# A change to a kernel

A Trainium2 kernel in Tile for eight cores. Each change is traced through the code before it is run; then its result is given, and at the end why.

## The inputs

From the reference program:

~~~python
kernel_name = 'mk_flamingo_gated_d1_seqx_r4_e62d9c'
~~~

The reference program's inputs, by name, type and shape, before any split over the cores:

~~~text
x: bfloat16 [32, 128, 256]
ctx_1024: bfloat16 [32, 128, 256]
g_xattn: bfloat16 [1]
g_ffn: bfloat16 [1]
L0_xattn_Wt: bfloat16 [128, 128]
L0_xattn_Wp: bfloat16 [128, 128]
L0_xattn_Wg: bfloat16 [128, 128]
L0_xattn_Wz: bfloat16 [8, 16, 16]
L0_xattn_gamma: bfloat16 [128]
L0_xattn_beta: bfloat16 [128]
L0_ffn_Wq: bfloat16 [512, 256]
L0_ffn_keys: bfloat16 [4, 128, 2, 64]
L0_ffn_down_embed: bfloat16 [4096, 256]
L0_ffn_up_embed: bfloat16 [4096, 256]
L0_ffn_Wg: bfloat16 [1024, 256]
L0_ffn_Wu: bfloat16 [1024, 256]
L0_ffn_Wd: bfloat16 [256, 1024]
~~~

## The kernel

This version passes the check below.

~~~python
import concourse.bass as bass
from concourse import mybir
BF = mybir.dt.bfloat16
F32 = mybir.dt.float32
U32 = mybir.dt.uint32
U16 = mybir.dt.uint16
ALU = mybir.AluOpType
AF = mybir.ActivationFunctionType
AX = mybir.AxisListType
PSUM = bass.MemoryType.PSUM
P = 128
NB = 4
D = 256
NIX = 32
EPS = 1e-5
ORDER = """
S.1.0 H.1 a.0 Y a.0 S.1.1 a.0 a.0 I.1 D.0.0 a.0 H.0 a.0 a.0 M.0.0 z a.1 s.0.0 z I.8 z D.0.1 z a.1 e.0.0 z a.1 D.0.2 z
a.1 s.0.1 z a.1 D.0.3 a.1 s.0.2 a.1 a.1 M.0.1 h s.0.3 a.1 h M.0.2 e.0.1 a.1 h M.0.3 e.0.2 a.1 h M.0.4 a.1 e.0.3 h a.1
h h M.0.5 e.0.4 a.1 M.0.6 n.0 h e.0.5 N.0 a.1 M.0.7 h e.0.6 a.1 h a.1 T.0 S.0.1 h t.0 h a.1 h D.0.4 e.0.7 a.0 H.2 n.1
a.0 a.0 D.0.5 s.0.4 a.0 a.0 N.1 D.0.6 a.0 s.0.5 a.0 a.0 H.3 T.1 a.0 s.0.6 D.0.7 a.0 t.1 a.0 a.0 D.0.8 a.0 s.0.7 E a.0
a.0 a.0 S.3.0 a.0 s.0.8 a.0 a.0 S.3.1 a.0 a.0 i.3.0 a.0 a.1 S.2.0 a.0 q.0 i.3.1 M.1.0 a.1 b.0 Q.0 a.1 M.1.1 b.0 e.1.0
a.1 e.1.1 b.0 b.0 b.0 i.2.0 b.0 b.0 g.1.0.G b.0 a.1 b.0 a.1 M.1.2 b.0 a.1 b.0 a.1 M.1.3 b.0 e.1.2 g.0.0.V g.0.1.G
M.1.4 b.0 e.1.3 M.1.5 b.0 e.1.4 o.0.G M.1.6 e.1.5 M.1.7 e.1.6 D.0.9 e.1.7 D.0.10 s.0.9 a.1 g.1.1.G a.1 a.1 G.0.0 a.2
q.1 a.1 s.0.10 D.0.11 a.2 v.0.0.0 b.1 g.0.2.G D.0.12 g.0.3.V v.0.0.1 b.1 D.0.13 s.0.11 a.2 F.0.m s.0.12 b.1 a.2 a.2
s.0.13 a.2 a.2 a.3 Q.1 D.0.14 a.3 v.0.0.2 b.1 D.0.15 b.1 v.0.0.3 b.1 b.1 b.1 S.2.1 a.3 s.0.14 b.1 a.3 G.0.1 b.1 a.3
i.2.1 b.1 D.1.0 a.3 v.0.1.0 b.1 a.2 b.1 v.0.1.1 s.0.15 b.1 o.1.G v.0.1.2 D.1.1 v.0.1.3 D.1.2 s.1.0 s.1.1 D.1.3 a.2
w.0.1.G s.1.2 a.2 G.1.0 a.2 s.1.3 a.2 a.2 D.1.4 a.2 v.1.0.0 a.2 D.1.5 a.3 v.1.0.1 a.2 a.3 D.1.6 a.2 v.1.0.2 w.0.0.G
a.3 F.0.1 v.1.0.3 a.2 a.3 a.2 a.3 s.1.4 a.2 a.3 G.1.1 s.1.5 a.2 a.2 a.3 s.1.6 D.1.7 a.2 a.3 w.0.3.G a.2 v.1.1.0 a.3
F.0.0 a.2 a.3 v.1.1.1 a.2 a.2 a.3 v.1.1.2 D.1.8 a.2 a.2 a.3 v.1.1.3 a.2 D.1.9 a.3 q.2 b.2 s.1.7 w.1.0.G F.0.3 a.3 b.2
Q.2 s.1.8 a.3 b.2 s.1.9 D.1.10 b.2 b.2 b.2 b.2 D.1.11 b.2 s.1.10 a.3 b.2 w.1.1.G a.3 D.1.12 b.2 a.3 s.1.11 b.2 a.3
D.1.13 b.2 s.1.12 a.3 b.2 D.1.14 s.1.13 b.2 D.1.15 s.1.14 o.2.G F.1.1 s.1.15 F.1.0 a.3 a.3 a.3 q.3 w.0.2.V w.1.2.G
G.2.0 Q.3 a.3 F.0.2 v.2.0.0 g.1.2.V b.3 v.2.0.1 b.3 F.1.m v.2.0.2 w.1.3.G v.2.0.3 f.0.V b.3 b.3 G.2.1 b.3 b.3 b.3 b.3
F.1.2 v.2.1.0 b.3 b.3 b.3 v.2.1.1 g.1.3.G b.3 F.1.3 v.2.1.2 b.3 v.2.1.3 A.0 b.3 L f.1.A w.2.3.G o.3.V F.2.m w.2.2.V
w.2.0.V G.3.0 w.2.1.G F.2.3 d.0.3 v.3.0.0 v.3.0.1 b.3 F.2.2 v.3.0.2 A.1 m.0.1 G.3.1 m.0.0 m.0.2 F.2.1 v.3.1.0 d.1.2
v.3.1.1 m.1.0 F.2.0 d.1.3 m.1.1 f.2.V U.0 A.2 U.1
""".split()
OPEN = min(ORDER.index(e) for e in ORDER if e == "G.0.0" or e.startswith("F.0"))
def input_shard_spec():
    s = (("core_a", "core_b", "hbm"), None, None)
    return {"x": s, "ctx_1024": s}
def kernel(tc, ins, outs):
    nc = tc.nc
    out = outs[0]
    V, S, T, G = nc.vector, nc.scalar, nc.tensor, nc.gpsimd
    RG = [list(range(8))]
    ET = mybir.EngineType
    order = {ET.PE, ET.Activation, ET.DVE, ET.Pool}
    with tc.manual_schedule(engines=order), tc.tile_pool(name="const", bufs=1) as cp, tc.tile_pool(name="work", bufs=2) as wp:
        hp_cm = tc.tile_pool(name="head", bufs=1)
        hp = hp_cm.__enter__()
        xr = ins["x"].rearrange("b c d -> c b d")
        cr = ins["ctx_1024"].rearrange("b c d -> c b d")
        xt = [cp.tile([P, 2, D], BF, name="xt%d" % i) for i in range(2)]
        ct = [cp.tile([P, 2, D], BF, name="ct%d" % i) for i in range(2)]
        wx = cp.tile([P, 3, P], BF, name="wx")
        wz = cp.tile([P, 16], BF, name="wz")
        gam = cp.tile([P, 4], BF, name="gam")
        nc.sync.dma_start(out=xt[0][:], in_=xr[:, 0:2])
        S.dma_start(out=wz[:], in_=ins["L0_xattn_Wz"].rearrange("g o c -> (g o) c"))
        nc.sync.dma_start(out=ct[0][:], in_=cr[:, 0:2])
        S.dma_start(out=wx[:, 0, :], in_=ins["L0_xattn_Wt"][:, :])
        nc.sync.dma_start(out=wx[:, 1, :], in_=ins["L0_xattn_Wp"][:, :])
        S.dma_start(out=wx[:, 2, :], in_=ins["L0_xattn_Wg"][:, :])
        nc.sync.dma_start(out=xt[1][:], in_=xr[:, 2:4])
        nc.sync.dma_start(out=ct[1][:], in_=cr[:, 2:4])
        keysT = cp.tile([P, 512], BF, name="keysT")
        wq = cp.tile([P, 4, D], BF, name="wq")
        for p in range(2):
            nc.sync.dma_start(
                out=wq[p * 64:(p + 1) * 64],
                in_=ins["L0_ffn_Wq"][p * 256:(p + 1) * 256, :].rearrange("(h n) d -> n h d", h=4),
            )
        nc.sync.dma_start_transpose(out=keysT[:], in_=ins["L0_ffn_keys"].rearrange("h k p n -> (h k) (p n)"))
        dnT = [cp.tile([P, 2, 2048], BF, name="dnT%d" % q) for q in range(2)]
        for q in range(2):
            nc.sync.dma_start_transpose(out=dnT[q][:], in_=ins["L0_ffn_down_embed"][q * 2048:(q + 1) * 2048, :])
        wgfT = cp.tile([P, 2, 1024], BF, name="wgfT")
        wufT = cp.tile([P, 2, 1024], BF, name="wufT")
        nc.sync.dma_start_transpose(out=wgfT[:], in_=ins["L0_ffn_Wg"][:, :])
        nc.sync.dma_start_transpose(out=wufT[:], in_=ins["L0_ffn_Wu"][:, :])
        wdT = cp.tile([P, 8, D], BF, name="wdT")
        nc.sync.dma_start_transpose(out=wdT[:], in_=ins["L0_ffn_Wd"][:, :])
        up = cp.tile([P, NIX, D], BF, name="up")
        nc.sync.dma_start(out=up[:], in_=ins["L0_ffn_up_embed"].rearrange("(a p) d -> p a d", p=P))
        mhalf = cp.tile([P, 2], F32, name="mhalf")
        ones = cp.tile([P, P], BF, name="ones")
        one = cp.tile([P, 1], F32, name="one")
        G.memset(one[:], 1.0)
        spun = cp.tile([P, 256], BF, name="spun")
        warm = cp.tile([P, 1], F32, name="warm")
        ident = cp.tile([P, P], BF, name="ident")
        gm = cp.tile([P, 8, 16], BF, name="gm")
        V.memset(spun[:], 0.0)
        V.memset(mhalf[:], -0.5)
        S.activation(warm[:], mhalf[:, 0:1], AF.Silu)
        G.memset(ones[:], 1.0)
        G.affine_select(out=ident[:], in_=ones[:], pattern=[[-1, P]], compare_op=ALU.is_equal, fill=0.0,
                        base=0, channel_multiplier=1)
        G.affine_select(out=gm[:], in_=ones[:].rearrange("p (a b) -> p a b", b=16), pattern=[[-16, 8], [0, 16]],
                        compare_op=ALU.is_ge, fill=0.0, base=0, channel_multiplier=1)
        G.affine_select(out=gm[:], in_=gm[:], pattern=[[16, 8], [0, 16]],
                        compare_op=ALU.is_ge, fill=0.0, base=15, channel_multiplier=-1)
        for c, n in ((2, "g_xattn"), (3, "g_ffn")):
            G.dma_start(out=gam[:, c:c + 1], in_=ins[n].rearrange("(o c) -> o c", o=1).to_broadcast([P, 1]))
        for c, n in ((0, "gamma"), (1, "beta")):
            G.dma_start(out=gam[:, c:c + 1], in_=ins["L0_xattn_" + n].rearrange("(c o) -> c o", o=1))
        gm16 = cp.tile([P, P], F32, name="gm16")
        gth = cp.tile([P, 2], F32, name="gth")
        tgg = cp.tile([P, 2], F32, name="tgg")
        hnc = [cp.tile([P, D], F32, name="hnc%d" % b) for b in range(NB)]
        hnT = [cp.tile([P, 2, 2 * P], BF, name="hnT%d" % i) for i in range(2)]
        AT = cp.tile([P, 2, 1024], BF, name="AT")
        sil = [cp.tile([P, NIX, 2 * P], BF, name="sil%d" % i) for i in range(2)]
        aT = [cp.tile([P, 8, 2 * P], BF, name="aT%d" % i) for i in range(2)]
        mine = [cp.tile([P, D], BF, name="mine%d" % b) for b in range(3)]
        every = [cp.tile([P, 8, D], BF, name="every%d" % b) for b in range(NB)]
        last_m = [cp.tile([P, P], BF, name="last_m%d" % c) for c in range(2)]
        with tc.tile_pool(name="psm", bufs=3, space=PSUM) as pm:
            pw_cm = tc.tile_pool(name="ps1", bufs=1, space=PSUM)
            ps = pw_cm.__enter__()
            wxT = cp.tile([P, 2, P], BF, name="wxT")
            w2T = cp.tile([P, P], BF, name="w2T")
            def fold_pg():
                ptr = pm.tile([P, 2, P], BF, name="mm")
                for i in range(2):
                    T.transpose(ptr[:, i, :], wx[:, 1 + i, :], ident[:])
                S.activation(wxT[:], ptr[:], AF.Copy)
            wzbT = cp.tile([P, P], BF, name="wzbT")
            def fold_z():
                wzbd = cp.tile([P, 8, 16], BF, name="wzbd")
                V.tensor_tensor(out=wzbd[:], in0=gm[:], in1=wz[:].unsqueeze(1).to_broadcast([P, 8, 16]), op=ALU.mult)
                ptr2 = pm.tile([P, P], BF, name="mm")
                T.transpose(ptr2[:], wzbd[:].rearrange("p a b -> p (a b)"), ident[:])
                V.tensor_copy(wzbT[:], ptr2[:])
            def fold_t():
                pw2 = pm.tile([P, P], F32, name="mm")
                T.matmul(pw2[:], lhsT=wx[:, 0, :], rhs=wzbT[:], start=True, stop=True)
                V.tensor_copy(w2T[:], pw2[:])
            class Pair:
                def __init__(self, hf):
                    self.hf, self.x2, self.c2, self.hn = hf, xt[hf], ct[hf], [None, None]
                def new(self, shape, name, dt=F32):
                    t = hp.tile(shape, dt, name="%s_%d" % (name, self.hf))
                    setattr(self, name, t)
                    return t
                def rsqrt(self, name, var):
                    ve = self.new([P, 2], "ve" + name)
                    V.tensor_scalar(ve[:], var, EPS, None, op0=ALU.add)
                    G.tensor_tensor(out=self.new([P, 2], name)[:], in0=ve[:], in1=mhalf[:], op=ALU.pow)
                def x_stats(self):
                    st, mv = self.new([P, 2, 6], "st"), self.new([P, 2, 2], "mv")
                    for i in range(2):
                        V.bn_stats(st[:, i, :], self.x2[:, i, :])
                    for i in range(2):
                        V.bn_aggr(mv[:, i, :], st[:, i, :])
                    self.rsqrt("rs", mv[:, :, 1])
                def x_shift(self):
                    V.scalar_tensor_tensor(out=self.new([P, 2], "nb")[:], in0=self.mv[:, :, 0], scalar=-1.0, in1=self.rs[:],
                                           op0=ALU.mult, op1=ALU.mult)
                def x_norm(self, i):
                    if i == 0:
                        self.new([P, 2, D], "xn", BF)
                    S.activation(self.xn[:, i, :], self.x2[:, i, :], AF.Identity, bias=self.nb[:, i:i + 1], scale=self.rs[:, i:i + 1])
                def p_mm(self):
                    self.pp = ps.tile([P, 2, D], F32, name="pp")
                    T.matmul(self.pp[:], lhsT=wxT[:, 0, :], rhs=self.xn[:], start=True, stop=True)
                def g_mm0(self):
                    self.pg = ps.tile([P, 2, D], F32, name="pg")
                    T.matmul(self.pg[:], lhsT=wxT[:, 1, :], rhs=self.c2[:], start=True, stop=True)
                def g_mm1(self):
                    S.activation(self.new([P, 2, D], "gsb")[:], self.pg[:], AF.Copy)
                def y_mm(self):
                    self.py = ps.tile([P, 2, D], F32, name="py%d" % self.hf)
                    T.matmul(self.py[:], lhsT=w2T[:], rhs=self.c2[:], start=True, stop=True)
                def zt_(self):
                    zt = self.new([P, 2, D], "z")
                    S.activation(zt[:], self.c2[:], AF.Copy, scale=gth[:, 0:1])
                def z_(self):
                    G.tensor_tensor(out=self.z[:], in0=self.z[:], in1=self.x2[:], op=ALU.add)
                def y_stats(self):
                    self.new([P, 2, 3], "sp"), self.new([P, 2, 6], "sty"), self.new([P, 2, 2], "mvy")
                    for i in range(2):
                        V.bn_stats(self.sty[:, i, :], self.py[:, i, :])
                def att(self, i):
                    sp, mvy = self.sp, self.mvy
                    V.bn_aggr(mvy[:, i, :], self.sty[:, i, :])
                    jk = wp.tile([P, D], BF, name="jk")
                    V.scalar_tensor_tensor(out=jk[:], in0=self.pp[:, i, :], scalar=2.0, in1=self.gsb[:, i, :],
                                           op0=ALU.mult, op1=ALU.mult, accum_out=sp[:, i, 0:1])
                    V.tensor_copy(sp[:, i, 1:2], mvy[:, i, 0:1])
                    V.scalar_tensor_tensor(out=sp[:, i, 2:3], in0=mvy[:, i, 0:1], scalar=mvy[:, i, 0:1], in1=mvy[:, i, 1:2],
                                           op0=ALU.mult, op1=ALU.add)
                def sums(self):
                    self.pgs = pm.tile([P, 2, 3], F32, name="mm")
                    T.matmul(self.pgs[:], lhsT=gm16[:], rhs=self.sp[:], start=True, stop=True)
                def a_var(self):
                    g, t1, t2 = self.pgs, self.new([P, 2], "t1"), self.new([P, 2], "t2")
                    gs = self.new([P, 2, 3], "gs")
                    V.tensor_copy(gs[:], g[:])
                    yield
                    V.tensor_tensor(out=t1[:], in0=gs[:, :, 1], in1=gs[:, :, 1], op=ALU.mult)
                    yield
                    V.tensor_tensor(out=t2[:], in0=gs[:, :, 0], in1=gs[:, :, 0], op=ALU.mult)
                    yield
                    V.tensor_tensor(out=t1[:], in0=gs[:, :, 2], in1=t1[:], op=ALU.subtract)
                    yield
                    V.tensor_tensor(out=t2[:], in0=t1[:], in1=t2[:], op=ALU.mult)
                    yield
                    ve = self.new([P, 2], "verv")
                    V.tensor_scalar(ve[:], t2[:], EPS, None, op0=ALU.add)
                    yield
                    G.tensor_tensor(out=self.new([P, 2], "rv")[:], in0=ve[:], in1=mhalf[:], op=ALU.pow)
                    yield
                def h_(self):
                    sc, cb = self.new([P, 2], "sc"), self.new([P, 2], "cb")
                    sth, mvh = self.new([P, 2, 6], "sth"), self.new([P, 2, 2], "mvh")
                    ve, self.rs2, self.nb2 = self.new([P, 2], "veh"), self.new([P, 2], "rs2"), self.new([P, 2], "nb2")
                    V.scalar_tensor_tensor(out=sc[:], in0=self.gs[:, :, 0], scalar=tgg[:, 0:1], in1=self.rv[:], op0=ALU.mult, op1=ALU.mult)
                    yield
                    for i in range(2):
                        b = 2 * self.hf + i
                        V.scalar_tensor_tensor(out=hnc[b][:], in0=self.py[:, i, :], scalar=sc[:, i:i + 1], in1=self.z[:, i, :],
                                               op0=ALU.mult, op1=ALU.add)
                        yield
                        V.bn_stats(sth[:, i, :], hnc[b][:])
                        yield
                        V.bn_aggr(mvh[:, i, :], sth[:, i, :])
                        yield
                        V.tensor_scalar(ve[:, i:i + 1], mvh[:, i, 1:2], EPS, None, op0=ALU.add)
                        yield
                        G.tensor_tensor(out=self.rs2[:, i:i + 1], in0=ve[:, i:i + 1], in1=mhalf[:, :1], op=ALU.pow)
                        yield
                    V.tensor_tensor(out=cb[:], in0=sc[:], in1=self.gs[:, :, 1], op=ALU.mult)
                    yield
                    V.tensor_scalar(cb[:], cb[:], -1.0, tgg[:, 1:2], op0=ALU.mult, op1=ALU.add)
                    yield
                def h_nb(self, i):
                    V.scalar_tensor_tensor(out=self.nb2[:, i:i + 1], in0=self.mvh[:, i, 0:1], scalar=-1.0, in1=self.rs2[:, i:i + 1],
                                           op0=ALU.mult, op1=ALU.mult)
                def h_norm(self, i, E):
                    x = hnc[2 * self.hf + i]
                    self.hn[i] = hn = wp.tile([P, D], BF, name="hn%d" % i)
                    if E is S:
                        S.activation(hn[:], x[:], AF.Identity, bias=self.nb2[:, i:i + 1], scale=self.rs2[:, i:i + 1])
                    else:
                        E.tensor_scalar(hn[:], x[:], self.rs2[:, i:i + 1], self.nb2[:, i:i + 1], op0=ALU.mult, op1=ALU.add)
                def h_tr(self, i):
                    self.hn[i], hn = pm.tile([P, 2, P], BF, name="mm"), self.hn[i]
                    for k in range(2):
                        T.transpose(self.hn[i][:, k, :], hn[:, k * P:(k + 1) * P], ident[:])
                def h_out(self, i):
                    return S.activation(hnT[self.hf][:, :, i * P:(i + 1) * P], self.hn[i][:], AF.Copy)
                def h_shift(self, i):
                    x = hnc[2 * self.hf + i]
                    G.tensor_scalar(x[:], x[:], self.cb[:, i:i + 1], None, op0=ALU.add)
            def fold_keys():
                for p in range(2):
                    for dc in range(2):
                        pa = pm.tile([P, 512], F32, name="mm")
                        for h in range(4):
                            T.matmul(pa[:, h * P:(h + 1) * P], lhsT=wq[p * 64:(p + 1) * 64, h, dc * P:(dc + 1) * P],
                                     rhs=keysT[p * 64:(p + 1) * 64, h * P:(h + 1) * P], start=True, stop=True)
                        S.activation(AT[:, dc, p * 512:(p + 1) * 512], pa[:], AF.Copy)
                        yield
            sims, acc, psim = {}, {}, {}
            def score(b, hf):
                if b >= 2 and b not in sims:
                    sim = cp.tile([P, 8, P], F32, name="sim%d" % b)
                    sims[b] = [sim[:, 0:4, :], sim[:, 4:8, :]]
                pS = ps.tile([P, 512], F32, name=(("pg", "pp"), ("py0", "junk"))[b][hf]) if b < 2 else pm.tile([P, 512], F32, name="mm")
                psim[b, hf, "mm"] = [T.matmul(pS[:], lhsT=hnT[b // 2][:, k, (b % 2) * P:(b % 2 + 1) * P],
                                              rhs=AT[:, k, hf * 512:(hf + 1) * 512], start=(k == 0), stop=(k == 1)) for k in range(2)]
                if b < 2:
                    sims.setdefault(b, [None, None])[hf] = pS[:].rearrange("p (h k) -> p h k", k=P)
                psim[b, hf] = pS
            def score_out(b, hf):
                S.activation(sims[b][hf], psim[b, hf][:], AF.Copy)
            def down(pr, u):
                acc["D", pr, u] = pw = pm.tile([P, 2, 256], F32, name="mm")
                for i in range(2):
                    ix = 2 * u + i
                    for k in range(2):
                        T.matmul(pw[:, i], lhsT=dnT[ix // 16][:, k, (ix % 16) * P:(ix % 16 + 1) * P], rhs=hnT[pr][:, k, :],
                                 start=(k == 0), stop=(k == 1))
            def down_out(pr, u):
                S.activation(sil[pr][:, 2 * u:2 * u + 2, :], acc.pop(("D", pr, u))[:], AF.Silu)
            def mlp(pr, n):
                acc["M", pr, n] = pw = pm.tile([P, 2, 256], F32, name="mm")
                for i in range(2):
                    c = n // 2 * 2 + i
                    for k in range(2):
                        T.matmul(pw[:, i], lhsT=(wgfT, wufT)[n % 2][:, k, c * P:(c + 1) * P], rhs=hnT[pr][:, k, :],
                                 start=(k == 0), stop=(k == 1))
            def mlp_out(pr, n):
                gated[pr, n] = e = wp.tile([P, 2, 256], BF, name=("sg", "su")[n % 2], bufs=5)
                S.activation(e[:], acc.pop(("M", pr, n))[:], (AF.Silu, AF.Copy)[n % 2])
            gated = {}
            def gate(pr, u, E):
                E.tensor_tensor(out=aT[pr][:, 2 * u:2 * u + 2, :], in0=gated.pop((pr, 2 * u))[:], in1=gated.pop((pr, 2 * u + 1))[:], op=ALU.mult)
            iota = cp.tile([P, P], BF, name="iota")
            iota8 = cp.tile([P, 8, 8, 8], BF, name="iota8")
            st_ = {}
            def pick_a(b):
                sim = sims[b]
                m8 = wp.tile([P, 8, 8], F32, name="m8")
                mi = wp.tile([P, 8, 8], U32, name="mi")
                for i in range(9):
                    if i < 8:
                        V.max(out=m8[:, i, :], in_=sim[i // 4][:, i % 4, :])
                        yield
                    if i > 0:
                        V.max_index(out=mi[:, i - 1, :], in_max=m8[:, i - 1, :], in_values=sim[(i - 1) // 4][:, (i - 1) % 4, :])
                        yield
                cand = wp.tile([P, 4, 8, 8], F32, name="cand")
                V.tensor_tensor(out=cand[:], in0=m8[:, 0:4, :].unsqueeze(3).to_broadcast([P, 4, 8, 8]),
                                in1=m8[:, 4:8, :].unsqueeze(2).to_broadcast([P, 4, 8, 8]), op=ALU.add)
                yield
                mib = wp.tile([P, 8, 8], BF, name="mib")
                V.tensor_copy(mib[:], mi[:])
                yield
                s8 = wp.tile([P, 4, 8], F32, name="s8")
                pk = wp.tile([P, 4, 8], U16, name="pk")
                for h in range(5):
                    if h < 4:
                        V.max(out=s8[:, h, :], in_=cand[:, h].rearrange("p a b -> p (a b)"))
                        yield
                    if h > 0:
                        V.max_index(out=pk[:, h - 1, :], in_max=s8[:, h - 1, :], in_values=cand[:, h - 1].rearrange("p a b -> p (a b)"))
                        yield
                dd = wp.tile([P, 4, 8], F32, name="dd")
                st_[b] = {"dd": dd, "mib": mib}
                V.tensor_tensor(out=dd[:], in0=s8[:], in1=s8[:, :, 0:1].to_broadcast([P, 4, 8]), op=ALU.subtract)
                yield
                ab = wp.tile([P, 2, 32, 2], U16, name="ab")
                pk2 = pk[:].rearrange("p h k -> p (h k)").unsqueeze(2).to_broadcast([P, 32, 2])
                V.tensor_scalar(ab[:, 0], pk2, 3, None, op0=ALU.logical_shift_right)
                yield
                V.tensor_scalar(ab[:, 1], pk2, 7, None, op0=ALU.bitwise_and)
                yield
                eq = wp.tile([P, 8, 8, 8], BF, name="eq")
                st_[b].update(eq=eq, ab=ab)
                V.tensor_tensor(out=eq[:].rearrange("p s k (a t) -> p (s k) a t", t=2),
                                in0=iota8[:].rearrange("p s k (a t) -> p (s k) a t", t=2),
                                in1=ab[:].rearrange("p s k t -> p (s k) t").unsqueeze(2).to_broadcast([P, 64, 4, 2]), op=ALU.is_equal)
                yield
            def pick_t(b):
                th = wp.tile([P, 4, 8], F32, name="th")
                S.activation(th[:], st_[b]["dd"][:], AF.Tanh, scale=0.5)
                st_[b]["th"] = th
            def pick_d(b):
                dn = wp.tile([P, 4, 8], F32, name="dn")
                S.activation(dn[:], st_[b]["th"][:], AF.Identity, bias=one[:], scale=-1.0)
                st_[b]["dn"] = dn
            hot = {}
            def pick_b(b):
                eq, mib = st_[b]["eq"], st_[b]["mib"]
                V.tensor_tensor(out=eq[:], in0=eq[:], in1=mib[:].unsqueeze(2).to_broadcast([P, 8, 8, 8]), op=ALU.mult)
                yield
                idx = wp.tile([P, 8, 8], BF, name="idx")
                with nc.allow_low_precision("sum of one nonzero small integer"):
                    V.tensor_reduce(out=idx[:], in_=eq[:], axis=AX.X, op=ALU.add)
                yield
                cl = wp.tile([P, 4, 8], BF, name="cl")
                V.tensor_scalar(cl[:], idx[:, 0:4], 31.5, 127.0, op0=ALU.is_ge, op1=ALU.mult)
                yield
                th, dn = st_[b]["th"], st_[b]["dn"]
                V.reciprocal(dn[:], dn[:])
                yield
                pack = wp.tile([P, 3, 4, 8], BF, name="pack")
                V.tensor_scalar(pack[:, 0], idx[:, 0:4], 31.0, None, op0=ALU.min)
                yield
                ee = wp.tile([P, 4, 8], F32, name="ee")
                V.scalar_tensor_tensor(out=ee[:], in0=th[:], scalar=1.0, in1=dn[:], op0=ALU.add, op1=ALU.mult)
                yield
                V.tensor_tensor(out=pack[:, 1], in0=idx[:, 4:8], in1=cl[:], op=ALU.max)
                yield
                zs = wp.tile([P, 4], F32, name="zs")
                V.tensor_reduce(out=zs[:], in_=ee[:], axis=AX.X, op=ALU.add)
                yield
                V.reciprocal(zs[:], zs[:])
                yield
                V.tensor_tensor(out=pack[:, 2], in0=ee[:], in1=zs[:].unsqueeze(2).to_broadcast([P, 4, 8]), op=ALU.mult)
                yield
                pT = wp.tile([P, 3, 32], BF, name="pT")
                V.transpose(out=pT[:].rearrange("p a b -> p (a b)"), in_=pack[:].rearrange("p a b c -> p (a b c)"))
                yield
                T2 = wp.tile([P, 3, 32, 2], BF, name="T2")
                V.tensor_copy(T2[:], pT[:].unsqueeze(3).to_broadcast([P, 3, 32, 2]))
                yield
                oA = wp.tile([P, 32, 32], BF, name="oA")
                oB = wp.tile([P, 32, P], BF, name="oB")
                hot[b] = (oA, oB, T2)
                V.tensor_tensor(out=pairs(oA[:]), in0=iot(32, 32), in1=row(T2[:, 0], 32), op=ALU.is_equal)
                yield
                cut = (0, 16, 32) if b == 3 else (0, 32)
                for g0, g1 in zip(cut, cut[1:]):
                    V.tensor_tensor(out=pairs(oB[:, g0:g1, :]), in0=iot(P, g1 - g0), in1=row(T2[:, 1, g0:g1], P), op=ALU.is_equal)
                    yield
            def pairs(ap):
                return ap.rearrange("p g (a t) -> p g a t", t=2)
            def iot(n, g):
                return iota[:, 0:n].rearrange("p (a t) -> p a t", t=2).unsqueeze(1).to_broadcast([P, g, n // 2, 2])
            def row(r, n):
                return r.unsqueeze(2).to_broadcast([P, r.shape[1], n // 2, 2])
            def pick_w(b, E):
                oA, oB, T2 = hot[b]
                E.tensor_tensor(out=pairs(oA[:]), in0=pairs(oA[:]), in1=row(T2[:, 2], 32), op=ALU.mult)
            def steps(gen, n=99):
                for _ in range(n):
                    if next(gen, 0) == 0:
                        return
            def spin(n):
                junk = ps.tile([P, 256], F32, name="junk")
                for _ in range(n):
                    T.matmul(junk[:], lhsT=spun[:, :P], rhs=spun[:], start=True, stop=True)
            gXs, pgs, pos, begun = {}, {}, {}, {}
            def spread(b, q):
                oA, oB = hot[b][:2]
                if q == 0:
                    gXs[b] = gp.tile([P, NIX, P], BF, name="gX")
                pgs[b, q] = pg4 = pG.tile([P, 4, 16, 32], F32, name="pg4")
                for g in range(16):
                    for j in range(4):
                        T.matmul(pg4[:, j, g, :], lhsT=oB[32 * j:32 * j + 32, 16 * q + g, :],
                                 rhs=oA[32 * j:32 * j + 32, 16 * q + g, :], start=True, stop=True,
                                 tile_position=(32 * j, 0))
            def tok(t, q, j, t0=0):
                t0 += 32 * j + 16 * q
                return t[:, :, t0:t0 + 16]
            def pgx(ap):
                return ap.rearrange("p x g -> p g x")
            taken = {}
            def apart(b, q, who, inst):
                both = taken.setdefault((b, q), {"S": [], "V": []})
                both[who].append(inst)
                for other in both["V" if who == "S" else "S"]:
                    tc.declare_no_dep(inst.ins, other.ins, reason="other PSUM banks, other tokens of gX")
            def spread_out(b, q, j):
                apart(b, q, "S", S.activation(pgx(tok(gXs[b], q, j)), pgs[b, q][:, j], AF.Copy))
            def spread_weigh(b, q, j):
                apart(b, q, "V", V.tensor_tensor(out=pgx(tok(gXs[b], q, j)), in0=pgs[b, q][:, j],
                                                 in1=pgx(tok(sil[b // 2], q, j, (b % 2) * P)), op=ALU.mult))
            def weigh_tok(b, q, j):
                V.tensor_tensor(out=tok(gXs[b], q, j), in0=tok(gXs[b], q, j), in1=tok(sil[b // 2], q, j, (b % 2) * P), op=ALU.mult)
            def weigh(b, c, E):
                gX, cs = gXs[b], slice(8 * c, 8 * c + 8)
                E.tensor_tensor(out=gX[:, cs, :], in0=gX[:, cs, :], in1=sil[b // 2][:, cs, (b % 2) * P:(b % 2 + 1) * P], op=ALU.mult)
            def fin(b, c):
                if b not in pos:
                    pos[b], begun[b] = pm.tile([P, D], F32, name="mm") if b == 1 else pso.tile([P, D], F32, name="po"), 0
                for n in range(8):
                    if c == "m":
                        l, r = aT[b // 2][:, n, (b % 2) * P:(b % 2 + 1) * P], wdT[:, n, :]
                    else:
                        l, r = gXs[b][:, 8 * int(c) + n, :], up[:, 8 * int(c) + n, :]
                    T.matmul(pos[b][:], lhsT=l, rhs=r, start=(begun[b] == 0), stop=(begun[b] == 39))
                    begun[b] += 1
            fos = {}
            def fin_take(b, e):
                if e == "V":
                    V.scalar_tensor_tensor(out=mine[b][:], in0=pos[b][:], scalar=gth[:, 1:2], in1=hnc[b][:], op0=ALU.mult, op1=ALU.add)
                else:
                    fos[b] = fo = wp.tile([P, D], F32, name="fo")
                    S.activation(fo[:], pos[b][:], AF.Copy, scale=gth[:, 1:2])
            def send(src, dst, sem):
                inc = cc.remote_dma_broadcast_einops(dst, src, remote_sem=sem, repeat="R p f -> S p R f")
                cc.wait_inc(sem, inc, acquire=[dst])
            def store(b):
                nc.sync.dma_start(out=out.rearrange("(r b) c d -> b c r d", r=8)[b], in_=every[b][:])
            def fin_out(b):
                if b in fos:
                    G.tensor_tensor(out=mine[b][:], in0=fos[b][:], in1=hnc[b][:], op=ALU.add)
                send(mine[b][:], every[b][:], cc.sems[b])
                store(b)
            dcs = [slice(c * P, (c + 1) * P) for c in range(2)]
            def last_mlp():
                pos[3] = [pm.tile([P, P], F32, name="mm") for _ in range(2)]
                for c in range(2):
                    for i in range(8):
                        T.matmul(pos[3][c][:], lhsT=aT[1][:, i, P:2 * P], rhs=wdT[:, i, dcs[c]], start=(i == 0), stop=False)
            def last_up(c):
                for ix in range(NIX):
                    T.matmul(pos[3][c][:], lhsT=gXs[3][:, ix, :], rhs=up[:, ix, dcs[c]], start=False, stop=(ix == NIX - 1))
            def last_out():
                for c in range(2):
                    V.scalar_tensor_tensor(out=last_m[c][:], in0=pos[3][c][:], scalar=gth[:, 1:2], in1=hnc[3][:, dcs[c]],
                                           op0=ALU.mult, op1=ALU.add)
                    send(last_m[c][:], every[3][:, :, dcs[c]], cc.sems[3 + c])
                store(3)
            pa, pb, h1 = [pick_a(b) for b in range(4)], [pick_b(b) for b in range(4)], []
            def shares():
                for e in every:
                    G.tensor_copy(e[:, 0, 0:1], hnc[3][:, 0:1])
            def iotas(n):
                if n == "8":
                    G.iota(iota8[:], pattern=[[0, 8], [0, 8], [1, 8]], base=0, channel_multiplier=0, allow_small_or_imprecise_dtypes=True)
                else:
                    G.iota(iota[:], pattern=[[1, P]], base=0, channel_multiplier=0, allow_small_or_imprecise_dtypes=True)
            E_ = {"V": V, "G": G}
            stages = {
                "Y": lambda: H1.sums(), "z": lambda: next(av),
                "S": lambda b, h: score(int(b), int(h)), "i": lambda b, h: score_out(int(b), int(h)),
                "h": lambda: next(h1[0]), "n": lambda i: H1.h_nb(int(i)), "N": lambda i: H1.h_norm(int(i), G),
                "T": lambda i: H1.h_tr(int(i)), "t": lambda i: H1.h_out(int(i)), "I": iotas,
                "H": lambda b: (H0, H1)[int(b) // 2].h_shift(int(b) % 2), "E": shares,
                "D": lambda p, u: down(int(p), int(u)), "s": lambda p, u: down_out(int(p), int(u)),
                "M": lambda p, u: mlp(int(p), int(u)), "e": lambda p, u: mlp_out(int(p), int(u)),
                "g": lambda p, u, e: gate(int(p), int(u), E_[e]),
                "a": lambda b: next(pa[int(b)]), "b": lambda b: next(pb[int(b)]),
                "q": lambda b: pick_t(int(b)), "Q": lambda b: pick_d(int(b)), "o": lambda b, e: pick_w(int(b), E_[e]),
                "G": lambda b, q: spread(int(b), int(q)), "v": lambda b, q, j: spread_out(int(b), int(q), int(j)),
                "d": lambda q, j: spread_weigh(3, int(q), int(j)), "m": lambda q, j: weigh_tok(3, int(q), int(j)),
                "w": lambda b, c, e: weigh(int(b), int(c), E_[e]), "F": lambda b, c: fin(int(b), c),
                "f": lambda b, e: fin_take(int(b), e), "A": lambda b: fin_out(int(b)),
                "L": last_mlp, "U": lambda c: last_up(int(c)),
            }
            def stage(e):
                k, *a = e.split(".")
                stages[k](*a)
            H0, H1 = Pair(0), Pair(1)
            spin(14)
            H0.x_stats()
            fold_z()
            fold_pg()
            H0.x_shift()
            fold_t()
            H0.y_mm()
            H0.g_mm0()
            H0.x_norm(0)
            H0.x_norm(1)
            H1.x_stats()
            V.tensor_scalar(gm16[:], gm[:].rearrange("p a b -> p (a b)"), 1.0 / 16.0, None, op0=ALU.mult)
            H0.y_stats()
            H0.p_mm()
            H0.g_mm1()
            S.activation(gth[:], gam[:, 2:4], AF.Tanh)
            spin(9)
            H0.att(0)
            H0.att(1)
            H0.sums()
            H0.zt_()
            H0.z_()
            H1.x_shift()
            V.tensor_scalar(tgg[:], gam[:, 0:2], gth[:, 0:1], None, op0=ALU.mult)
            H1.g_mm0()
            H1.y_mm()
            H1.g_mm1()
            spin(6)
            H1.x_norm(0)
            H1.x_norm(1)
            H1.p_mm()
            steps(H0.a_var())
            H1.zt_()
            H1.y_stats()
            fold, h0 = fold_keys(), H0.h_()
            steps(fold, 2)
            steps(h0, 8)
            H0.h_nb(0)
            H0.h_norm(0, S)
            steps(fold, 1)
            spin(8)
            steps(h0, 3)
            H1.z_()
            H1.att(0)
            H0.h_nb(1)
            steps(h0, 1)
            H0.h_norm(1, V)
            steps(h0)
            H0.h_tr(0)
            H0.h_out(0)
            spin(2)
            steps(fold)
            score(0, 0)
            H0.h_tr(1)
            i_out = H0.h_out(1)
            for m in psim[0, 0, "mm"]:
                tc.declare_no_dep(i_out.ins, m.ins, reason="columns of the other tile")
            H1.att(1)
            av = H1.a_var()
            h1.append(H1.h_())
            for e in ORDER[:OPEN]:
                stage(e)
            pw_cm.__exit__(None, None, None)
            hp_cm.__exit__(None, None, None)
            with tc.tile_pool(name="gx", bufs=3) as gp, tc.tile_pool(name="psG", bufs=1, space=PSUM) as pG, tc.tile_pool(name="pso", bufs=1, space=PSUM) as pso, \
                    tc.collective(replica_groups=RG, shared_outs=[e[:] for e in every], sems=5) as cc:
                for e in ORDER[OPEN:]:
                    stage(e)
                last_out()
~~~

## The check

Each version is built for the chip and then run in the instruction-level simulator with its race detector on. The run must end, and the outputs must be finite and agree with the reference within bounds. A version can fail by a data race, a semaphore race, a deadlock, NaN or inf, wrong values, a read of memory that it has not written, or a refusal by the build. The simulator fills memory that was never written with NaN and refuses most reads of bytes that still belong to an earlier tile. Tile gives a tile its slot at its first write; tiles of one tag take their slots in the order in which the code first writes them, while other ready work may be reordered; a deadlock over slots is found when the kernel is built.

## Change 1, to the kernel above

~~~diff
--- before.py
+++ after.py
@@ -14,25 +14,25 @@
 NIX = 32
 EPS = 1e-5
 ORDER = """
-S.1.0 H.1 a.0 Y a.0 S.1.1 a.0 a.0 I.1 D.0.0 a.0 H.0 a.0 a.0 M.0.0 z a.1 s.0.0 z I.8 z D.0.1 z a.1 e.0.0 z a.1 D.0.2 z
-a.1 s.0.1 z a.1 D.0.3 a.1 s.0.2 a.1 a.1 M.0.1 h s.0.3 a.1 h M.0.2 e.0.1 a.1 h M.0.3 e.0.2 a.1 h M.0.4 a.1 e.0.3 h a.1
-h h M.0.5 e.0.4 a.1 M.0.6 n.0 h e.0.5 N.0 a.1 M.0.7 h e.0.6 a.1 h a.1 T.0 S.0.1 h t.0 h a.1 h D.0.4 e.0.7 a.0 H.2 n.1
-a.0 a.0 D.0.5 s.0.4 a.0 a.0 N.1 D.0.6 a.0 s.0.5 a.0 a.0 H.3 T.1 a.0 s.0.6 D.0.7 a.0 t.1 a.0 a.0 D.0.8 a.0 s.0.7 E a.0
-a.0 a.0 S.3.0 a.0 s.0.8 a.0 a.0 S.3.1 a.0 a.0 i.3.0 a.0 a.1 S.2.0 a.0 q.0 i.3.1 M.1.0 a.1 b.0 Q.0 a.1 M.1.1 b.0 e.1.0
-a.1 e.1.1 b.0 b.0 b.0 i.2.0 b.0 b.0 g.1.0.G b.0 a.1 b.0 a.1 M.1.2 b.0 a.1 b.0 a.1 M.1.3 b.0 e.1.2 g.0.0.V g.0.1.G
-M.1.4 b.0 e.1.3 M.1.5 b.0 e.1.4 o.0.G M.1.6 e.1.5 M.1.7 e.1.6 D.0.9 e.1.7 D.0.10 s.0.9 a.1 g.1.1.G a.1 a.1 G.0.0 a.2
-q.1 a.1 s.0.10 D.0.11 a.2 v.0.0.0 b.1 g.0.2.G D.0.12 g.0.3.V v.0.0.1 b.1 D.0.13 s.0.11 a.2 F.0.m s.0.12 b.1 a.2 a.2
-s.0.13 a.2 a.2 a.3 Q.1 D.0.14 a.3 v.0.0.2 b.1 D.0.15 b.1 v.0.0.3 b.1 b.1 b.1 S.2.1 a.3 s.0.14 b.1 a.3 G.0.1 b.1 a.3
-i.2.1 b.1 D.1.0 a.3 v.0.1.0 b.1 a.2 b.1 v.0.1.1 s.0.15 b.1 o.1.G v.0.1.2 D.1.1 v.0.1.3 D.1.2 s.1.0 s.1.1 D.1.3 a.2
-w.0.1.G s.1.2 a.2 G.1.0 a.2 s.1.3 a.2 a.2 D.1.4 a.2 v.1.0.0 a.2 D.1.5 a.3 v.1.0.1 a.2 a.3 D.1.6 a.2 v.1.0.2 w.0.0.G
-a.3 F.0.1 v.1.0.3 a.2 a.3 a.2 a.3 s.1.4 a.2 a.3 G.1.1 s.1.5 a.2 a.2 a.3 s.1.6 D.1.7 a.2 a.3 w.0.3.G a.2 v.1.1.0 a.3
-F.0.0 a.2 a.3 v.1.1.1 a.2 a.2 a.3 v.1.1.2 D.1.8 a.2 a.2 a.3 v.1.1.3 a.2 D.1.9 a.3 q.2 b.2 s.1.7 w.1.0.G F.0.3 a.3 b.2
-Q.2 s.1.8 a.3 b.2 s.1.9 D.1.10 b.2 b.2 b.2 b.2 D.1.11 b.2 s.1.10 a.3 b.2 w.1.1.G a.3 D.1.12 b.2 a.3 s.1.11 b.2 a.3
-D.1.13 b.2 s.1.12 a.3 b.2 D.1.14 s.1.13 b.2 D.1.15 s.1.14 o.2.G F.1.1 s.1.15 F.1.0 a.3 a.3 a.3 q.3 w.0.2.V w.1.2.G
-G.2.0 Q.3 a.3 F.0.2 v.2.0.0 g.1.2.V b.3 v.2.0.1 b.3 F.1.m v.2.0.2 w.1.3.G v.2.0.3 f.0.V b.3 b.3 G.2.1 b.3 b.3 b.3 b.3
-F.1.2 v.2.1.0 b.3 b.3 b.3 v.2.1.1 g.1.3.G b.3 F.1.3 v.2.1.2 b.3 v.2.1.3 A.0 b.3 L f.1.A w.2.3.G o.3.V F.2.m w.2.2.V
-w.2.0.V G.3.0 w.2.1.G F.2.3 d.0.3 v.3.0.0 v.3.0.1 b.3 F.2.2 v.3.0.2 A.1 m.0.1 G.3.1 m.0.0 m.0.2 F.2.1 v.3.1.0 d.1.2
-v.3.1.1 m.1.0 F.2.0 d.1.3 m.1.1 f.2.V U.0 A.2 U.1
+I.8 a.0 a.0 a.0 Y a.0 H.1 S.1.0 a.0 z a.0 z M.0.0 z a.1 I.1 a.1 H.0 D.0.0 z a.1 e.0.0 z a.1 S.1.1 a.1 s.0.0 a.1 a.1
+S.0.1 a.1 z a.1 M.0.1 z a.1 a.1 M.0.2 a.1 e.0.1 a.1 a.1 M.0.3 a.1 e.0.2 h g.0.0.G a.1 M.0.4 a.1 e.0.3 a.1 M.0.5 a.1
+a.1 e.0.4 a.1 g.0.1.G a.1 M.0.6 a.1 a.1 e.0.5 a.1 a.1 M.0.7 a.1 e.0.6 a.1 h g.0.2.G D.0.1 a.1 e.0.7 a.0 a.0 D.0.2 q.1
+a.1 s.0.1 a.0 g.0.3.G D.0.3 a.0 s.0.2 b.1 D.0.4 a.0 s.0.3 a.0 D.0.5 h s.0.4 b.1 D.0.6 s.0.5 h D.0.7 a.0 s.0.6 h a.0 h
+a.0 D.0.8 a.0 s.0.7 h D.0.9 s.0.8 n.0 h N.0 D.0.10 a.0 s.0.9 h D.0.11 a.0 h s.0.10 a.0 a.0 h a.0 T.0 a.0 s.0.11 a.0
+D.0.12 a.0 n.1 a.0 t.0 a.0 N.1 D.0.13 a.0 a.0 s.0.12 a.0 h a.0 T.1 q.0 s.0.13 h D.0.14 b.0 H.2 t.1 b.1 b.0 D.0.15 Q.0
+Q.1 s.0.14 M.1.0 H.3 b.0 b.0 s.0.15 b.0 M.1.1 b.0 b.0 b.0 e.1.0 b.1 E M.1.2 b.0 b.1 e.1.1 b.0 b.1 b.1 M.1.3 b.1 e.1.2
+b.0 g.1.0.G b.1 b.0 M.1.4 b.1 e.1.3 b.0 M.1.5 e.1.4 b.0 o.0.G S.3.0 e.1.5 S.3.1 i.3.0 S.2.0 i.3.1 S.2.1 i.2.0 b.1
+g.1.1.G M.1.6 a.3 i.2.1 b.1 a.3 M.1.7 b.1 e.1.6 G.0.0 g.1.2.G e.1.7 b.1 F.0.m v.0.0.0 o.1.G v.0.0.1 D.1.0 v.0.0.2
+D.1.1 v.0.0.3 a.3 D.1.2 s.1.0 a.2 a.2 a.2 s.1.1 G.0.1 g.1.3.G a.2 a.2 s.1.2 D.1.3 a.3 a.3 a.3 v.0.1.0 D.1.4 a.3 a.2
+v.0.1.1 a.2 D.1.5 a.2 v.0.1.2 a.2 a.2 a.2 v.0.1.3 a.2 a.2 s.1.3 a.2 G.1.0 w.0.1.G a.2 s.1.4 a.2 D.1.6 a.2 s.1.5 a.2
+a.2 D.1.7 a.2 a.2 s.1.6 a.2 a.2 D.1.8 a.2 s.1.7 a.2 a.2 a.2 D.1.9 w.0.0.G a.2 a.2 q.2 a.3 s.1.8 F.0.1 a.3 a.2 Q.2
+v.1.0.0 a.3 b.2 v.1.0.1 D.1.10 a.3 b.2 v.1.0.2 w.0.3.G D.1.11 a.3 v.1.0.3 b.2 F.0.0 b.2 b.2 s.1.9 b.2 b.2 b.2 a.3
+s.1.10 b.2 G.1.1 a.3 b.2 s.1.11 a.3 w.0.2.G D.1.12 b.2 a.3 v.1.1.0 b.2 D.1.13 a.3 v.1.1.1 b.2 D.1.14 s.1.12 b.2 F.0.3
+s.1.13 o.2.G s.1.14 F.0.2 v.1.1.2 v.1.1.3 D.1.15 f.0.A w.1.2.V w.1.3.G G.2.0 a.3 s.1.15 a.3 a.3 a.3 F.1.2 a.3 v.2.0.0
+a.3 a.3 a.3 a.3 v.2.0.1 a.3 a.3 a.3 F.2.m q.3 a.3 v.2.0.2 w.1.0.G b.3 Q.3 v.2.0.3 F.1.3 b.3 b.3 b.3 G.2.1 b.3 b.3 b.3
+w.1.1.G b.3 F.1.0 b.3 v.2.1.0 b.3 b.3 v.2.1.1 b.3 L v.2.1.2 b.3 v.2.1.3 b.3 A.0 F.1.1 w.2.1.G o.3.V F.1.m w.2.3.V
+w.2.0.V G.3.0 f.1.A F.2.3 b.3 A.1 v.3.0.0 v.3.0.1 w.2.2.G F.2.1 v.3.0.2 d.0.3 m.0.1 m.0.2 G.3.1 m.0.0 F.2.0 d.1.2
+v.3.1.0 v.3.1.1 d.1.3 F.2.2 m.1.1 m.1.0 f.2.A U.0 A.2 U.1
 """.split()
 OPEN = min(ORDER.index(e) for e in ORDER if e == "G.0.0" or e.startswith("F.0"))
 def input_shard_spec():
@@ -569,12 +569,12 @@
             H0.h_tr(0)
             H0.h_out(0)
             spin(2)
-            steps(fold)
             score(0, 0)
             H0.h_tr(1)
             i_out = H0.h_out(1)
             for m in psim[0, 0, "mm"]:
                 tc.declare_no_dep(i_out.ins, m.ins, reason="columns of the other tile")
+            steps(fold)
             H1.att(1)
             av = H1.a_var()
             h1.append(H1.h_())
~~~

### Trace

1. The hunks in order.
 - Hunk 1 replaces the `ORDER` text. This reorders the stage calls on PE, ACT, DVE and Pool, and moves `OPEN`. It touches the `mm` slots (3), the `ps` tags `pp/pg/py0/junk`, `pg4`, `po`, `gX` (3), and the work tags (2, with `sg/su` 5). Engine letters change as well: `g.0.0`, `g.0.3` and `g.1.2` go to G, `f.0` and `f.2` go to A, `w.0.2` goes to G, and several `w.1`/`w.2` entries swap.
 - Hunk 2 moves `steps(fold)` from before `score(0, 0)` to after the `declare_no_dep` loop. It touches `AT`, `mm` and `hnT[0]`.

2. Hunk 2: does `score(0,0)` read an `AT` block not yet written? `fold_keys` yields four times, in the order (p,dc) = (0,0), (0,1), (1,0), (1,1). `steps(fold, 2)` and `steps(fold, 1)` ran the first three. Score half 0 reads `AT[:, k, 0:512]` for k=0,1, which are the first two blocks. The moved call writes `AT[:, 1, 512:1024]`, first needed by `S.1.1` and `S.0.1` in `ORDER`. This closes.

3. Is the no-dependency declaration still true? Score 0 reads `hnT[0]` columns 0:128, and `h_out(1)` writes 128:256. The columns are disjoint, so nothing is lost. `h_tr(1)` has its reader before the fourth fold tile is taken, so at most two `mm` tiles are live.

4. Generator counts come next, since an extra `next` raises StopIteration and a missing one loses work.
 - `pick_a`: 16 search steps, then cand 17, mib 18, eight for s8/pk (19–26), dd 27, ab 28–29, eq 30.
 - `a.0`: 6 in line 1, 2 in line 3, 6 in line 4, 9 in line 5, 7 in line 6, which makes 30.
 - `a.1`: 7, 12, 10, 1, which makes 30.
 - `a.2`: 6 in line 10, 12 in line 11, 12 in line 12, which makes 30.
 - `a.3`: 2, 5, 2, 4, 4, 5, 8 over lines 9, 10, 12, 13, 14, 15, 16, which makes 30.
 - `z` has 7 and `a_var` yields 7. `h` has 13 and `h_` yields 1+10+2.
 - `b.0`, `b.1` and `b.2` have 14 each. `b.3` has 15, matching its split `oB`.

5. Is `sims[b][1]` still None when `pick_a` reaches half 1? Step 8 is the max of i=4. `a.0` stands at 6 when `S.0.1` comes and takes step 8 in line 3. `a.1` step 8 follows `S.1.1`, which stands just before its step 5. For b=2 and b=3, `i.3.0`, `i.3.1` and `i.2.0` precede `a.3` step 1. `i.2.1` follows that step, but `a.2` starts only in line 10. This closes.

6. The new early `S` stages reuse PSUM tags. `S.1.0` takes `py0`, whose last readers are in `steps(h0, 8)`. `S.0.1` takes `pp`, last read by `H1.att(1)`, written out before `ORDER`. `S.1.1` takes `junk`, used only by `spin`. All are earlier in program order.

7. `OPEN` is now `G.0.0` in line 9. Does anything from the closed `ps` or `head` pools come later? `a.0` and `a.1` read their PSUM sims only up to step 16, and both finished by line 6. The last `h`, `n`, `N` and `H` entries are in lines 5–7. `E` in line 7 comes after `H.3` and before the collective opens. PSUM then holds 3 `mm` + 4 `pg4` + 1 `po` = 8 banks.

8. Slot deadlock in `mm`: is a fourth tile first written while three await a later reader?
 - First trips: `Y` is freed by the first `z`. `M.0.0` and `D.0.0` make 2.
 - Lines 2–8 alternate between 1 and 2. At `T.0` the live tiles are the transpose and `D.0.11`; at `T.1`, the transpose and `D.0.13`. `S.3.0` joins only `M.1.5`.
 - Middle: `D.1.2` makes 3, then `s.1.0` frees one. `D.1.5` makes 3 (`D.1.3` to `D.1.5`), and `s.1.3` precedes `D.1.6`. `D.1.11` makes 3, and `s.1.9` to `s.1.11` precede `D.1.12`. `D.1.14` makes 3, then `s.1.12`.
 - End: `pos[1]` comes from `mm` at `F.1.2`, after `s.1.15`, so 1 is live. `L` adds two, making 3. No further `mm` tile follows. Never four.

9. `po` has one slot. `F.0` runs m,1,0,3,2, which is 40 matmuls, then `f.0.A`, and only later `F.2.m`. `F.1` runs 2,3,0,1,m, then `f.1.A`. `F.2` runs m,3,1,0,2, then `f.2.A`. Start and stop fall at 0 and 39 each time.

10. `pg4` has one slot. Each `G.b.q` must follow four reads of the previous one. `G.0.1` follows `v.0.0.3`, `G.1.0` follows `v.0.1.3`, `G.1.1` follows `v.1.0.3`, `G.2.0` follows `v.1.1.3`, `G.2.1` follows `v.2.0.3`, and `G.3.0` follows `v.2.1.3`. `G.3.1` follows `v.3.0.0` to `v.3.0.2` and `d.0.3`. This closes.

11. Producers before `spread`: `o.0.G` follows `b.0` step 14, and `o.1.G` and `o.2.G` follow theirs. `o.3.V` follows `b.3` step 14. `G.3.0` reads `oB[:, 0:16]`, written at step 14. Step 15 writes 16:32 before `G.3.1`. `I.8` and `I.1` precede step 30 of `pick_a` and step 13 of `pick_b`.

12. Work tags with two buffers: `b.0` and `b.1` are complete before any third `mib`, `eq`, `th` or `dn`. `oA/oB` of batch 2 need those of batch 0, last read by `G.0.1` before `b.2` step 13. Batch 3 needs those of batch 1, last read by `G.1.1`. `Q.b` precedes the fourth `b.b` in each case: `Q.0` and `Q.1` in lines 6–7, `Q.2` before `b.2` starts, `Q.3` before the second `b.3`.

13. `fo` now has three users in two slots. `f.2.A` needs the first freed, and `A.0` in line 17 reads it earlier. `G.tensor_tensor` reads SBUF only (`fos`, `hnc`), which matters because the Trainium skill's PSUM page bars GpSimd from PSUM. All gates and weighs moved to G also have SBUF operands. `sg/su` stay below five, since every `g.0` precedes `e.1.0`. Each gate follows both of its `e` entries.

14. `gX` weighing: every `F.b.c` follows its `w.b.c`, and every `w` follows all eight `v` of its batch. `sil[0]` ends at `s.0.15` in line 7, `sil[1]` at `s.1.15` in line 15, before any `w.2`, `d` or `m`.

15. In batch 3, `v.3.0.0` (ACT) now writes `gX` first, and `d.0.3` (DVE) is declared independent of it. Could `d.0.3` overwrite batch 0's slot early? It reads `pg4` from `G.3.0`, and PE issues that after every `F.0` matmul. The PSUM page says matmuls complete in program order. For q=0, ACT reads banks 0–2 and DVE bank 3; for q=1, ACT 0–1 and DVE 2–3. The PSUM page puts a collision at bank × quadrant, so these stay apart. The `m` entries carry tracked dependencies on their `v`. `U.0` follows `m.1.1` and `m.1.0`.

16. The collective part keeps one send per semaphore, `A.0`, `A.1`, `A.2`, then `last_out`, in the same order on every core. The builder's internal wait placement is not printed.

17. All counts, slots and producer orders close. The riskiest new access is the ACT-first write of batch 3's `gX` beside the undeclared `d.0.3`; it closes through `G.3.0` standing after `F.0.2` on PE. The forecast is a pass.

Verdict before the run: it passes the check (chance of passing: 90 in 100).

### Result

The version passed the check.

## Why change 1 passed

A near version read memory that it had not written, or went out of bounds:

~~~text
concourse.bass_interp.WorkerFailure: Worker process crashed during simulation: 1 (exit code 1), 2 (exit code 1), 3 (exit code 1), 4 (exit code 1), 5 (exit code 1), 6 (exit code 1), 7 (exit code 1), 8 (exit code 1)
Worker 1 raised RuntimeError: Attempt to read data for sbuf tensor sil1_167 (id: 39) accessed memory that's partially uninitialized
(The other workers' errors are in this exception's `raised`, and on stderr.)
~~~

From that version to this one:

~~~diff
--- before.py
+++ after.py
@@ -15,23 +15,23 @@
 EPS = 1e-5
 ORDER = """
-H.1 a.0 a.0 a.0 S.1.0 a.0 I.8 a.0 a.0 S.1.1 a.0 a.1 H.0 a.1 Y a.1 M.0.0 z a.1 a.1 S.0.1 I.1 z e.0.0 z z a.1 D.0.0 z
-a.1 z a.1 M.0.1 z a.1 s.0.0 a.1 a.1 M.0.2 a.1 e.0.1 h a.1 M.0.3 a.1 e.0.2 g.0.0.G a.1 M.0.4 h e.0.3 a.1 M.0.5 h e.0.4
-g.0.1.G a.1 M.0.6 e.0.5 h a.1 h M.0.7 a.1 a.0 e.0.6 a.0 h D.0.1 h e.0.7 g.0.2.G a.0 D.0.2 n.0 h s.0.1 a.0 D.0.3 h
-s.0.2 a.0 h g.0.3.G D.0.4 a.0 s.0.3 a.0 a.0 D.0.5 a.0 s.0.4 a.0 h D.0.6 a.0 s.0.5 a.0 a.0 a.0 N.0 D.0.7 n.1 s.0.6 a.0
-a.0 a.0 N.1 D.0.8 a.0 s.0.7 a.0 a.0 h a.0 T.0 a.0 s.0.8 h T.1 a.0 H.3 a.1 t.0 b.0 D.0.9 t.1 a.1 q.0 a.1 S.3.0 b.0 Q.0
-E s.0.9 D.0.10 H.2 a.1 a.1 i.3.0 a.1 D.1.0 a.1 a.1 s.0.10 b.0 b.0 D.0.11 b.0 q.1 b.0 b.0 s.1.0 b.0 a.1 S.3.1 b.0 a.1
-s.0.11 b.0 a.1 D.1.1 i.3.1 b.0 b.1 M.1.0 Q.1 b.0 s.1.1 a.3 M.1.1 b.0 e.1.0 M.1.2 b.0 e.1.1 o.0.G M.1.3 e.1.2 M.1.4
-e.1.3 M.1.5 e.1.4 M.1.6 e.1.5 b.1 g.1.0.G G.0.0 e.1.6 a.3 M.1.7 b.1 b.1 v.0.0.0 g.1.1.G b.1 b.1 S.2.0 b.1 e.1.7 b.1
-a.3 b.1 S.2.1 a.3 i.2.0 b.1 a.3 g.1.2.G F.0.m b.1 i.2.1 a.2 a.2 v.0.0.1 a.2 a.2 g.1.3.G D.0.12 a.2 v.0.0.2 a.2 a.2
-D.0.13 v.0.0.3 a.2 a.2 D.0.14 a.2 s.0.12 a.2 a.2 s.0.13 G.0.1 a.2 a.2 s.0.14 a.2 D.1.2 a.2 a.2 v.0.1.0 D.1.3 a.2 a.2
-v.0.1.1 a.2 D.1.4 a.2 a.2 v.0.1.2 a.2 a.2 a.2 a.2 v.0.1.3 a.2 a.2 a.2 b.1 q.2 a.2 s.1.2 w.0.1.G b.1 s.1.3 D.1.5 b.1
-s.1.4 D.0.15 s.1.5 D.1.6 s.0.15 o.1.G F.0.1 Q.2 s.1.6 b.2 D.1.7 a.3 b.2 D.1.8 s.1.7 w.0.3.G a.3 G.1.0 a.3 s.1.8 b.2
-b.2 D.1.9 a.3 v.1.0.0 a.3 D.1.10 b.2 b.2 v.1.0.1 b.2 b.2 a.3 D.1.11 b.2 v.1.0.2 a.3 w.0.0.G b.2 a.3 F.0.3 v.1.0.3 b.2
-a.3 s.1.9 b.2 a.3 b.2 s.1.10 G.1.1 s.1.11 b.2 D.1.12 o.2.G v.1.1.0 F.0.0 s.1.12 v.1.1.1 D.1.13 v.1.1.2 D.1.14 a.3
-v.1.1.3 a.3 w.0.2.G F.1.m a.3 s.1.13 a.3 w.1.1.V s.1.14 w.1.0.V G.2.0 a.3 L a.3 v.2.0.0 a.3 w.1.3.G a.3 a.3 v.2.0.1
-a.3 a.3 a.3 F.0.2 a.3 a.3 q.3 v.2.0.2 a.3 v.2.0.3 b.3 F.1.0 Q.3 b.3 w.1.2.G f.0.A b.3 b.3 F.1.3 b.3 b.3 b.3 b.3 b.3
-b.3 G.2.1 b.3 A.0 F.1.1 b.3 v.2.1.0 b.3 v.2.1.1 b.3 F.1.2 v.2.1.2 v.2.1.3 o.3.V F.2.m w.2.2.G w.2.0.V G.3.0 f.1.V
-F.2.0 b.3 v.3.0.0 v.3.0.1 w.2.1.G D.1.15 v.3.0.2 m.0.0 m.0.1 F.2.2 s.1.15 d.0.3 m.0.2 G.3.1 w.2.3.V A.1 F.2.1 v.3.1.0
-d.1.3 v.3.1.1 d.1.2 F.2.3 m.1.1 m.1.0 f.2.V U.0 A.2 U.1
+I.8 a.0 a.0 a.0 Y a.0 H.1 S.1.0 a.0 z a.0 z M.0.0 z a.1 I.1 a.1 H.0 D.0.0 z a.1 e.0.0 z a.1 S.1.1 a.1 s.0.0 a.1 a.1
+S.0.1 a.1 z a.1 M.0.1 z a.1 a.1 M.0.2 a.1 e.0.1 a.1 a.1 M.0.3 a.1 e.0.2 h g.0.0.G a.1 M.0.4 a.1 e.0.3 a.1 M.0.5 a.1
+a.1 e.0.4 a.1 g.0.1.G a.1 M.0.6 a.1 a.1 e.0.5 a.1 a.1 M.0.7 a.1 e.0.6 a.1 h g.0.2.G D.0.1 a.1 e.0.7 a.0 a.0 D.0.2 q.1
+a.1 s.0.1 a.0 g.0.3.G D.0.3 a.0 s.0.2 b.1 D.0.4 a.0 s.0.3 a.0 D.0.5 h s.0.4 b.1 D.0.6 s.0.5 h D.0.7 a.0 s.0.6 h a.0 h
+a.0 D.0.8 a.0 s.0.7 h D.0.9 s.0.8 n.0 h N.0 D.0.10 a.0 s.0.9 h D.0.11 a.0 h s.0.10 a.0 a.0 h a.0 T.0 a.0 s.0.11 a.0
+D.0.12 a.0 n.1 a.0 t.0 a.0 N.1 D.0.13 a.0 a.0 s.0.12 a.0 h a.0 T.1 q.0 s.0.13 h D.0.14 b.0 H.2 t.1 b.1 b.0 D.0.15 Q.0
+Q.1 s.0.14 M.1.0 H.3 b.0 b.0 s.0.15 b.0 M.1.1 b.0 b.0 b.0 e.1.0 b.1 E M.1.2 b.0 b.1 e.1.1 b.0 b.1 b.1 M.1.3 b.1 e.1.2
+b.0 g.1.0.G b.1 b.0 M.1.4 b.1 e.1.3 b.0 M.1.5 e.1.4 b.0 o.0.G S.3.0 e.1.5 S.3.1 i.3.0 S.2.0 i.3.1 S.2.1 i.2.0 b.1
+g.1.1.G M.1.6 a.3 i.2.1 b.1 a.3 M.1.7 b.1 e.1.6 G.0.0 g.1.2.G e.1.7 b.1 F.0.m v.0.0.0 o.1.G v.0.0.1 D.1.0 v.0.0.2
+D.1.1 v.0.0.3 a.3 D.1.2 s.1.0 a.2 a.2 a.2 s.1.1 G.0.1 g.1.3.G a.2 a.2 s.1.2 D.1.3 a.3 a.3 a.3 v.0.1.0 D.1.4 a.3 a.2
+v.0.1.1 a.2 D.1.5 a.2 v.0.1.2 a.2 a.2 a.2 v.0.1.3 a.2 a.2 s.1.3 a.2 G.1.0 w.0.1.G a.2 s.1.4 a.2 D.1.6 a.2 s.1.5 a.2
+a.2 D.1.7 a.2 a.2 s.1.6 a.2 a.2 D.1.8 a.2 s.1.7 a.2 a.2 a.2 D.1.9 w.0.0.G a.2 a.2 q.2 a.3 s.1.8 F.0.1 a.3 a.2 Q.2
+v.1.0.0 a.3 b.2 v.1.0.1 D.1.10 a.3 b.2 v.1.0.2 w.0.3.G D.1.11 a.3 v.1.0.3 b.2 F.0.0 b.2 b.2 s.1.9 b.2 b.2 b.2 a.3
+s.1.10 b.2 G.1.1 a.3 b.2 s.1.11 a.3 w.0.2.G D.1.12 b.2 a.3 v.1.1.0 b.2 D.1.13 a.3 v.1.1.1 b.2 D.1.14 s.1.12 b.2 F.0.3
+s.1.13 o.2.G s.1.14 F.0.2 v.1.1.2 v.1.1.3 D.1.15 f.0.A w.1.2.V w.1.3.G G.2.0 a.3 s.1.15 a.3 a.3 a.3 F.1.2 a.3 v.2.0.0
+a.3 a.3 a.3 a.3 v.2.0.1 a.3 a.3 a.3 F.2.m q.3 a.3 v.2.0.2 w.1.0.G b.3 Q.3 v.2.0.3 F.1.3 b.3 b.3 b.3 G.2.1 b.3 b.3 b.3
+w.1.1.G b.3 F.1.0 b.3 v.2.1.0 b.3 b.3 v.2.1.1 b.3 L v.2.1.2 b.3 v.2.1.3 b.3 A.0 F.1.1 w.2.1.G o.3.V F.1.m w.2.3.V
+w.2.0.V G.3.0 f.1.A F.2.3 b.3 A.1 v.3.0.0 v.3.0.1 w.2.2.G F.2.1 v.3.0.2 d.0.3 m.0.1 m.0.2 G.3.1 m.0.0 F.2.0 d.1.2
+v.3.1.0 v.3.1.1 d.1.3 F.2.2 m.1.1 m.1.0 f.2.A U.0 A.2 U.1
 """.split()
 OPEN = min(ORDER.index(e) for e in ORDER if e == "G.0.0" or e.startswith("F.0"))
~~~

The fragile place is the last block of `sil[1]`. `down_out(1, 15)` writes `sil[1][:, 30:32, :]`, while `weigh_tok(3, q, j)` and `spread_weigh` read `tok(sil[1], ...)`, a token slice over all 32 index tiles, and `w.2.3` reads tiles 24 to 31. Code rule: a read placed before its write in `ORDER` has no write to wait for, so the write must come first.

The near version has `D.1.15 v.3.0.2 m.0.0 m.0.1 F.2.2 s.1.15`. Its `m.0.0` and `m.0.1` therefore stand before the Silu that fills tiles 30 and 31. The message, "sbuf tensor sil1_167 ... accessed memory that's partially uninitialized", fits: `sil[1]` was filled except for that block. It names no instruction; `m.0.0` is the likely reader, as the first such read in DVE order. The near version's `w.2.3.V` stands after `s.1.15` and is not the reader.

The passing version has `D.1.15 f.0.A w.1.2.V w.1.3.G G.2.0 a.3 s.1.15`, ahead of every `w.2`, `d` and `m`. The `w.1` entries in between use `sil[b // 2]` with b=1, which is `sil[0]`, complete at `s.0.15`. All sixteen `s.1.u` blocks thus precede the first read of `sil[1]`.

On a chip. No chip run of this version is shown, and a pass in the simulator leaves that open.

The trace in hindsight. The forecast was right. Step 14 decided it: "`sil[1]` at `s.1.15` in line 15, before any `w.2`, `d` or `m`" is exactly the order that the near version broke.

Step 8 says "Lines 2–8 alternate between 1 and 2": after `e.0.0` and `s.0.0` the count is 0 until `M.0.1`. Step 17 speaks of "the undeclared `d.0.3`": `apart` declares it against the ACT writes, as step 15 itself said. Step 17 also ranks that write as the riskiest, where the near version shows the late Silu block.

The generator counts, the `mm` peaks of 3 and the 40 matmuls per `F` recount correctly. Step 16 leaned on wait placement that is not printed; the pass settles that for the simulator only.

To carry over. When an issue order is rewritten, find the last producer of each buffer filled in blocks and check it against every reader, above all those such as `weigh_tok` that cut across all blocks.
